# A change to a kernel

A Trainium2 kernel in raw Bass. Each change is traced through the code before it is run; then its result is given, and at the end why.

## The inputs

From the reference program:

~~~python
kernel_name = 'mk_decoder_postln_d4_seqx_r8_7c8a6e'
~~~

The reference program's inputs, by name, type and shape:

~~~text
x: float32 [32, 128, 128]
ctx_512: float32 [32, 77, 64]
L0_attn_Wq: float32 [128, 128]
L0_attn_Wk: float32 [128, 128]
L0_attn_Wv: float32 [128, 128]
L0_attn_Wo: float32 [128, 128]
L0_xattn_Wq: float32 [128, 128]
L0_xattn_bq: float32 [128]
L0_xattn_Wk: float32 [64, 128]
L0_xattn_bk: float32 [128]
L0_xattn_Wv: float32 [64, 128]
L0_xattn_bv: float32 [128]
L0_ffn_Wfc_s: float32 [128, 512]
L0_ffn_bfc_s: float32 [512]
L0_ffn_Wproj_s: float32 [512, 128]
L0_ffn_bproj_s: float32 [128]
L0_ffn_Wr: float32 [128, 8]
L0_ffn_Wfc: float32 [8, 128, 512]
L0_ffn_bfc: float32 [8, 512]
L0_ffn_Wproj: float32 [8, 512, 128]
L0_ffn_bproj: float32 [8, 128]
L1_attn_Wq: float32 [4, 128, 128]
L1_attn_Wk: float32 [4, 128, 128]
L1_attn_Wv: float32 [4, 128, 128]
L1_attn_Wo: float32 [4, 128, 128]
L1_attn_bo: float32 [4, 128]
L1_attn_ln1_g: float32 [4, 128]
L1_attn_ln1_b: float32 [4, 128]
L1_attn_W1: float32 [4, 128, 512]
L1_attn_b1: float32 [4, 512]
L1_attn_W2: float32 [4, 512, 128]
L1_attn_b2: float32 [4, 128]
L1_attn_ln2_g: float32 [4, 128]
L1_attn_ln2_b: float32 [4, 128]
L1_xattn_Wq: float32 [128, 128]
L1_xattn_Wkv: float32 [256, 64]
L1_xattn_Wo: float32 [128, 128]
L1_ffn_gate_w: float32 [8, 128]
L1_ffn_gate_b: float32 [8]
L1_ffn_w0: float32 [8, 256, 128]
L1_ffn_b0: float32 [8, 256]
L1_ffn_w1: float32 [8, 256, 128]
L1_ffn_b1: float32 [8, 256]
L1_ffn_w2: float32 [8, 128, 256]
L1_ffn_b2: float32 [8, 128]
L2_attn_Wq: float32 [128, 128]
L2_attn_bq: float32 [128]
L2_attn_Wk: float32 [128, 128]
L2_attn_bk: float32 [128]
L2_attn_Wv: float32 [128, 128]
L2_attn_bv: float32 [128]
L2_attn_Wo: float32 [128, 128]
L2_attn_bo: float32 [128]
L2_xattn_ln1_g: float32 [128]
L2_xattn_ln1_b: float32 [128]
L2_xattn_ln2_g: float32 [128]
L2_xattn_ln2_b: float32 [128]
L2_xattn_a1_wq: float32 [16, 128, 32]
L2_xattn_a1_wk: float32 [16, 128, 32]
L2_xattn_a1_wv: float32 [16, 128, 32]
L2_xattn_a1_li1_w: float32 [512, 128]
L2_xattn_a1_li1_b: float32 [128]
L2_xattn_a1_lnx_g: float32 [128]
L2_xattn_a1_lnx_b: float32 [128]
L2_xattn_a1_lny_g: float32 [128]
L2_xattn_a1_lny_b: float32 [128]
L2_xattn_a1_ln3_g: float32 [128]
L2_xattn_a1_ln3_b: float32 [128]
L2_xattn_a1_li2_w: float32 [128, 512]
L2_xattn_a1_li2_b: float32 [512]
L2_xattn_a1_li3_w: float32 [512, 128]
L2_xattn_a1_li3_b: float32 [128]
L2_xattn_a2_wq: float32 [16, 128, 32]
L2_xattn_a2_wk: float32 [16, 64, 32]
L2_xattn_a2_wv: float32 [16, 64, 32]
L2_xattn_a2_li1_w: float32 [512, 128]
L2_xattn_a2_li1_b: float32 [128]
L2_xattn_a2_lnx_g: float32 [128]
L2_xattn_a2_lnx_b: float32 [128]
L2_xattn_a2_lny_g: float32 [64]
L2_xattn_a2_lny_b: float32 [64]
L2_xattn_a2_ln3_g: float32 [128]
L2_xattn_a2_ln3_b: float32 [128]
L2_xattn_a2_li2_w: float32 [128, 512]
L2_xattn_a2_li2_b: float32 [512]
L2_xattn_a2_li3_w: float32 [512, 128]
L2_xattn_a2_li3_b: float32 [128]
L2_ffn_weight: float32 [128, 128]
L3_attn_W_q: float32 [128, 128]
L3_attn_b_q: float32 [128]
L3_attn_W_k: float32 [128, 128]
L3_attn_b_k: float32 [128]
L3_attn_W_v: float32 [128, 128]
L3_attn_b_v: float32 [128]
L3_attn_W_o: float32 [128, 128]
L3_attn_b_o: float32 [128]
L3_attn_rel_k_table: float32 [5, 8]
L3_attn_rel_v_table: float32 [5, 8]
L3_xattn_Wq: float32 [128, 128]
L3_xattn_bq: float32 [128]
L3_xattn_Wk: float32 [64, 128]
L3_xattn_bk: float32 [128]
L3_xattn_Wv: float32 [64, 128]
L3_xattn_bv: float32 [128]
L3_ffn_Wq: float32 [128, 128]
L3_ffn_Wk: float32 [128, 128]
L3_ffn_Wv: float32 [128, 128]
L3_ffn_Wo: float32 [128, 128]
L3_ffn_bo: float32 [128]
L3_ffn_Wr: float32 [128, 8]
L3_ffn_We1: float32 [8, 128, 512]
L3_ffn_be1: float32 [8, 512]
L3_ffn_We2: float32 [8, 512, 128]
L3_ffn_be2: float32 [8, 128]
L3_ffn_ln1_g: float32 [128]
L3_ffn_ln1_b: float32 [128]
L3_ffn_ln2_g: float32 [128]
L3_ffn_ln2_b: float32 [128]
~~~

## The kernel

This version passes the check below. Parts that the changes do not touch are left out, as marked.

~~~python
from contextlib import ExitStack
import concourse.bass as bass
from concourse import mybir
F32 = mybir.dt.float32
BF16 = mybir.dt.bfloat16
I32 = mybir.dt.int32
U32 = mybir.dt.uint32
ALU = mybir.AluOpType
ACT = mybir.ActivationFunctionType
AX_X = mybir.AxisListType.X
P = 128
BATCH = 32
CTX_LEN, CTX_DIM = 77, 64
CHAINS = 2
PER = 4
GROUP = CHAINS * PER
GROUPS = BATCH // GROUP
# ... lines 18 to 24 left out
FRONT_ROWS, BACK_ROWS = (0, 1), (2, 3)
POOL_SUMS = (0, 1)
# ... lines 27 to 38 left out
OUTS = {}
# ... lines 40 to 197 left out
    for st in seq:
# ... lines 199 to 230 left out
def routing_steps(route, at, pairs):
    count = at + 1 + pairs
    return [(at, "logits", route)] + [(at + 1 + i, "choose", route) for i in range(pairs)] + \
        [(count, "count", route), (count + 1, "rows", route), (count + 1, "gate", route)] + \
        [(count + i, "number", route) for i in range(4)] + [(count + 4, "divide", route)]
def crossed_steps(name, at):
    return [(at - 3, "x_keys", name), (at - 1, "x_queries", name), (at, "x_scores", name), (at + 1, "x_norm", name),
# ... lines 238 to 244 stand in the diff
    + routing_steps("L0_route", 22, 6),
    "L1_xattn": HEAD + [(13, "squares", "L1_xattn_ln"), (14, "variance", "L1_xattn_ln")] + routing_steps("L1_route", 15, 6),
    "L2_attn": HEAD + [(13, "squares", "L2_attn_ln"), (14, "variance", "L2_attn_ln"), (15, "squares", "L2_ln1"),
# ... lines 248 to 267 left out
def stage_of(name, g, *kinds):
    return next(PARTS[tagged(name, g), kind] for kind in kinds if (tagged(name, g), kind) in PARTS)
class Flow:
    def __init__(self, flow):
# ... lines 272 to 278 stand in the diff
            return st, c, n % PER
        return None
    def due(self, slot):
        out = []
        for v, (st, c) in enumerate(self.visits):
# ... lines 284 to 299 left out
def segments(seq):
    out, combine, norms, prev = [], None, [], None
    for st in seq:
# ... lines 303 to 312 left out
        st["hooks"], st["drained"] = (0, 0, 0, 0) if st.get("D") == 32 else (0, 0, 1), 0 if st.get("linear") else 3
# ... lines 314 to 349 left out
    def made(self, label, key, by=1):
        self.counts[label] = self.counts.get(label, 0) + by
        assert (label, key) not in self.seen, (label, key)
        self.seen[(label, key)] = self.counts[label]
        return self.sem(label), by
    def have(self, label, key):
        assert not self.known or (label, key) in self.known, (label, key)
        return self.sem(label), self.known.get((label, key), 1)
# ... lines 358 to 363 left out
        before = self.tenant.get(i)
# ... lines 365 to 367 left out
    def where(self, tile):
        return self.place[tile]
def decoder(nc, io, known):
# ... lines 371 to 384 left out
    with ExitStack() as ctx:
        def sb(name, shape, dt=F32):
            return ctx.enter_context(nc.sbuf_tensor(name, shape, dt))
# ... lines 388 to 394 stand in the diff
        def W(name, rows=P):
            name, g = untagged(name)
            if name in small_at:
                o, n = small_at[name]
                return small[0:rows, o:o + n]
            slot, o, n = big_at[name, g]
            return slots[slot][0:rows, o:o + n]
# ... lines 402 to 444 left out
        work = sb("work", [P, 2, max(2048, 4 * TOK)])
        probs = [work[:, i, 0:2048].rearrange("p (r j t) -> p r j t", r=4, j=4) for i in range(2)]
        probsT = [sb(f"probsT{i}", [P, 4, 4, P]) for i in range(2)]
        hid = [work[:, c, 0:4 * TOK].rearrange("p (m t) -> p m t", m=4) for c in C]
# ... lines 449 to 458 left out
        diag = [B["y"][c][:, 0:PER * 32].rearrange("p (s i) -> p s i", s=PER) for c in C]
# ... lines 460 to 482 left out
        before = sb("before", [P, P], BF16)
        onesb = sb("onesb", [P, P], BF16)
        back = [sb(f"back{c}", [P, 2, PER, P]) for c in C]
# ... lines 486 to 612 left out
        made, have = ev.made, ev.have
# ... lines 614 to 621 left out
        def turned_by(st, r):
            return "turned_v" if st["post"] or r in VECTOR_TURNS else "turned_s"
# ... lines 624 to 650 left out
        def keyed(st):
            return untagged(st["name"])[0] in KEYED
# ... lines 653 to 663 left out
        def weight(st, n):
            return W(f"{st['name']}_W{n}", CTX_DIM if st["kv"] and n in "kv" else P)
# ... lines 666 to 673 left out
        with nc.Block() as block:
            @block.tensor
            def _(pe):
# ... lines 677 to 681 left out
                def bank(tile, freed_by, kind="flow"):
                    b, before = banks.take(kind, tile, freed_by)
                    if before is not None:
                        pe.wait_ge(*have(*before))
                    return b
                late = [iter(())]
                idle = [0]
                def warm(n, ring="flow"):
                    idle[0] += 1
                    b = bank(("warm", idle[0]), None, ring)
                    for _ in range(n):
                        nc.tensor.matmul(b[:], identb[:], mask["causal"][:].unsqueeze(1).to_broadcast([P, 4, P]),
                                         start=True, stop=True)
                    return b
# ... lines 696 to 722 left out
                def rows_of(st, n, c, src, w, rows, nk, width, ring="flow"):
                    b = bank(("v_raw", n, c), ("v", (n, c)), ring)
                    for s in S:
                        out = b[0:nk, s * width:(s + 1) * width]
                        ins = nc.tensor.matmul(out, src[0:rows, s * nk:(s + 1) * nk], w, start=True, stop=True)
                    ins.then_inc(*made("v_raw", (n, c)))
# ... lines 729 to 840 left out
                                    nc.tensor.matmul(banks.where(("scores", n, c, s, r))[:, 0:J * nk],
                                                     B["q"][c][g32, s * P:(s + 1) * P], km[c][g32, s, 0:J, 0:nk],
                                                     start=not st["mask"], stop=True
                                                     ).then_inc(*made("scores", (n, c, s, r)))
# ... lines 845 to 985 left out
                                    nc.tensor.matmul(banks.where(("keyed", n, c, s, r))[0:nk, j * P:(j + 1) * P], keys, queries,
                                                     start=j == 0 and not st["mask"], stop=False, skip_group_check=True)
# ... lines 988 to 1000 left out
                                ins = nc.tensor.matmul(banks.where(("keyed", n, c, s, r))[0:nk, j * P:(j + 1) * P],
                                                       top_pick[g32, j:j + 1].to_broadcast([32, nk]), topsT[g32, :], start=False, stop=True,
                                                       skip_group_check=True)
                                if j == 3:
                                    ins.then_inc(*made("keyed", (n, c, s, r)))
                    def totals(t, js):
                        c, s = items[t]
                        if js[0] == 0:
                            bank(("summed", n, c, s), ("log_sum", (n, c, s)), "wide")
                            for r in FRONT_ROWS + BACK_ROWS:
                                pe.wait_ge(*have("probsT", (n, c, s, r)))
                        b = banks.where(("summed", n, c, s))
                        for j in js:
                            for r in range(4):
                                g32 = slice(32 * r, 32 * r + 32)
                                if D == 32:
                                    ins = nc.tensor.matmul(b[g32, j * P:(j + 1) * P], average[0:nk, 0:32], probsT[t % 2][0:nk, r, j, :],
                                                           start=True, stop=True)
                                else:
                                    ins = nc.tensor.matmul(b[g32, 0:P], W("head_ones", nk)[:, 24 - 8 * j:56 - 8 * j],
                                                           probsT[t % 2][0:nk, r, j, :], start=j == 0, stop=j == 3)
                        if js[-1] == 3:
                            ins.then_inc(*made("summed", (n, c, s)))
# ... lines 1024 to 1166 left out
                        ins = nc.tensor.matmul(out, cols(B[st["src"]][c], s), W(st["base"] + "_Wr"), start=True,
                                               stop=True)
                    ins.then_inc(*made("logits", (n, c)))
                    yield
                def rows_out(st, c, ring="flow"):
                    n = st["name"]
                    b = bank(("row_raw", n, c), ("row", (n, c)), ring)
                    for s in S:
                        ins = nc.tensor.transpose(cols(b, s), cols(B[st["src"]][c], s), ident[:])
                    ins.then_inc(*made("row_raw", (n, c)))
                def count(st, c, ring):
                    n = st["name"]
                    b = bank(("rank_raw", n, c), ("rank", (n, c)), ring)
                    pe.wait_ge(*have("picked", (n, c)))
                    for s in S:
                        out = b[:, s * EXPERTS:(s + 1) * EXPERTS]
                        for i in range(s + 1):
                            nc.tensor.matmul(out, (onesb if i < s else before)[:], picked[c][:, i, :],
                                             start=(i == 0), stop=(i == s))
                    for s in S:
                        ins = nc.tensor.matmul(b[:, PER * EXPERTS:(PER + 1) * EXPERTS], onesb[:], picked[c][:, s, :],
                                               start=(s == 0), stop=(s == PER - 1))
                    ins.then_inc(*made("rank_raw", (n, c)))
# ... lines 1190 to 1291 left out
                        nc.tensor.matmul(b[:, 0:TOK], tern[:], B[st["src"]][c][:], start=True,
                                         stop=True).then_inc(*made("proj", (st["name"], c)))
# ... lines 1294 to 1306 left out
                            nc.tensor.matmul(banks.where(("scores", n, c, s, r))[:, 0:2 * P], B["q"][c][g32, s * P:(s + 1) * P],
                                             km[c][g32, s, 0:2, :], start=False, stop=True
                                             ).then_inc(*made("scores", (n, c, s, r)))
# ... lines 1310 to 1322 left out
                    def attend(t, n, c, s):
                        b = bank(("attended", n, c, s), ("context", (n, c, s)), "item_out")
                        pe.wait_ge(*have("turned_v", (n, c, s)))
                        pe.wait_ge(*have("v", (n, c)))
                        for j in range(2):
                            for r in range(2):
                                g32 = slice(32 * r, 32 * r + 32)
                                nc.tensor.matmul(b[g32, 0:P], vm16[c][:, s, j, g32], probsT[t % 2][:, r, j, :],
                                                 start=(j == 0), stop=(j == 1))
                        if s == 0:
                            pe.wait_ge(*have("lin_ctx", (n, c)))
                            pe.wait_ge(*have("lin_qTs", (n, c)))
                        nc.tensor.matmul(b[64:P, 64:P], lctx[c][:, s, :], qT[c][:, s * P + 64:(s + 1) * P],
                                         start=True, stop=True).then_inc(*made("attended", (n, c, s)))
# ... lines 1337 to 1354 left out
                            nc.tensor.matmul(b[0:64, 0:TOK], layer_weight(i, g, "W" + a), B["hn"][c][:], start=True, stop=True
                                             ).then_inc(*made(a + "_raw", (n, c)))
# ... lines 1357 to 1436 left out
                def flow(stage, second, then):
                    drain(second)
                    flow = Flow(stage["flow"])
                    item = flow.item
                    def queries_arrived(st, c):
                        n = st["name"]
                        if st["D"] == 32:
                            pe.wait_ge(*have("q", (n, c, 3)))
                            pe.wait_ge(*have("k_copy", (n, c, 3)))
                        else:
                            pe.wait_ge(*have("q", (n, c)))
                            pe.wait_ge(*have("k_masked_s", (n, c, 2)))
                            pe.wait_ge(*have("k_masked_v", (n, c, 3)))
                    def scores_and_keys(t, rows):
                        back = BACK_ROWS if rows == FRONT_ROWS else FRONT_ROWS
# ... lines 1452 to 1454 left out
                        if now:
                            st, c, s = now
                            n, nk = st["name"], st["nk"]
# ... lines 1458 to 1471 stand in the diff
                                n, nk = st["name"], st["nk"]
                                for r in rows:
                                    g32 = slice(32 * r, 32 * r + 32)
                                    b = banks.where(("scores", n, c, s, r))
                                    if st["D"] == 32:
                                        ins = nc.tensor.matmul(b[:, j * nk:(j + 1) * nk], q4[c][g32, j, s * P:(s + 1) * P],
                                                               k4[c][g32, j, s * nk:(s + 1) * nk], start=True, stop=True)
                                        if j == 3:
                                            ins.then_inc(*made("scores", (n, c, s, r)))
                                    elif j == 0:
                                        nc.tensor.matmul(b[:, 0:4 * nk], B["q"][c][g32, s * P:(s + 1) * P],
                                                         km[c][g32, s, :, 0:nk], start=not st["mask"], stop=True
                                                         ).then_inc(*made("scores", (n, c, s, r)))
                            if prev:
                                st, c, s = prev
                                n, nk = st["name"], st["nk"]
                                for r in back:
                                    g32 = slice(32 * r, 32 * r + 32)
                                    if st["D"] == 32:
                                        keys, queries = k4[c][g32, j, s * nk:(s + 1) * nk], q4[c][g32, j, s * P:(s + 1) * P]
                                    else:
                                        keys, queries = km[c][g32, s, j, 0:nk], B["q"][c][g32, s * P:(s + 1) * P]
                                    nc.tensor.matmul(banks.where(("keyed", n, c, s, r))[0:nk, j * P:(j + 1) * P], keys, queries,
# ... lines 1495 to 1501 stand in the diff
                    def shift(st, c, s, rows):
                        n, nk = st["name"], st["nk"]
                        if rows == BACK_ROWS:
                            pe.wait_ge(*have("tops_taken", (n, c, s)))
                        for j in range(4):
                            for r in rows:
                                g32 = slice(32 * r, 32 * r + 32)
                                ins = nc.tensor.matmul(banks.where(("keyed", n, c, s, r))[0:nk, j * P:(j + 1) * P],
                                                       top_pick[g32, j:j + 1].to_broadcast([32, nk]), topsT[g32, :],
# ... lines 1511 to 1522 stand in the diff
                                    ins = nc.tensor.matmul(b[g32, j * P:(j + 1) * P], average[0:nk, 0:32],
                                                           probsT[t % 2][0:nk, r, j, :], start=True, stop=True)
# ... lines 1525 to 1531 stand in the diff
# ... lines 1532 to 1535 left out
                    def attend(t, st, c, s):
                        n, nk = st["name"], st["nk"]
                        b = bank(("attended", n, c, s), ("context", (n, c, s)), "sums")
                        for r in range(4):
                            if st["post"]:
                                pe.wait_ge(*have("kept_v" if r in FRONT_ROWS else "kept_p", (n, c, s, r)))
                            elif not keyed(st):
                                pe.wait_ge(*have(turned_by(st, r), (n, c, s, r)))
# ... lines 1544 to 1555 left out
                        ins.then_inc(*made("attended", (n, c, s)))
# ... lines 1557 to 1563 stand in the diff
                            ins.then_inc(*made("turned", (n, c, s, r)))
                    def source(st, c, which):
                        if which == "q" or not st["kv"]:
# ... lines 1567 to 1573 left out
                    def keys(ts, st, c):
                        n, nk, g = st["name"], st["nk"], st["group"]
                        src = source(st, c, "k")
                        if st["D"] == 32:
                            if ts[0] == 0:
# ... lines 1579 to 1591 stand in the diff
                        n, g = st["name"], st["group"]
# ... lines 1593 to 1604 stand in the diff
                        n, nk, g = st["name"], st["nk"], st["group"]
                        src = source(st, c, "v")
                        if st["D"] == 32:
                            if ts[0] == 0:
# ... lines 1609 to 1627 stand in the diff
                                ins = nc.tensor.matmul(b[:, s * 32 + i * 16:s * 32 + (i + 1) * 16],
                                                       near[c][:, s, (2 + i) * P:(3 + i) * P], W("head_pick"),
                                                       start=True, stop=True)
# ... lines 1631 to 1637 stand in the diff
                                ins = nc.tensor.matmul(b[:, 0:TOK], piece_weight(untagged(n)[0], st["group"], "li1")
                                                       [:, j * P:(j + 1) * P], q4[c][:, j, :], start=(j == 0), stop=(j == 3))
                        else:
                            ins = nc.tensor.matmul(b[:, 0:TOK], weight(st, "o"), B[HEADS_OUT[st["part"]]][c][:],
                                                   start=True, stop=True)
                        ins.then_inc(*made("proj", (n, c)))
# ... lines 1644 to 1650 stand in the diff
                                         ).then_inc(*made("centred", (n, c)))
# ... lines 1652 to 1658 stand in the diff
                    def up(name, st, c):
                        g = st["group"]
                        mlp = stage_of(name, g, "mlp")
                        n = mlp["name"]
# ... lines 1663 to 1675 stand in the diff
                                                   [:, m * P:(m + 1) * P], hidden[m], start=(m == 0), stop=(m == 3))
# ... lines 1677 to 1683 stand in the diff
                    def x_keys(name, st, c):
# ... lines 1685 to 1704 stand in the diff
                            ins = nc.tensor.matmul(b[:, s * CTX_LEN:(s + 1) * CTX_LEN], cols(B["u"][c], s),
                                                   cross_keys[name][c][:, s * CTX_LEN:(s + 1) * CTX_LEN], start=True, stop=True)
# ... lines 1707 to 1720 stand in the diff
                            ins = nc.tensor.matmul(cols(b, s), cross_values[name][c][0:CTX_LEN, s, :],
                                                   cross_turned[name][c][0:CTX_LEN, s, :], start=True, stop=True)
                        ins.then_inc(*made("xout", (n, c)))
                    def logits(name, st, c):
# ... lines 1725 to 1739 stand in the diff
                    def others(slot):
                        for name, of, st, c in flow.due(slot):
                            if name in work:
                                work[name](of, st, c)
                    for t in flow.ticks:
                        now, prev, past = item(t), item(t - 1), item(t - 2)
                        scores_and_keys(t, FRONT_ROWS)
# ... lines 1747 to 1771 stand in the diff
                heads = dict(mha=mha_head, xattn=xattn_head, route=route_head)
                def front(seg, c):
# ... lines 1774 to 1804 left out
            def _(act):
# ... lines 1806 to 1827 left out
                def mha_head(st, c):
# ... lines 1829 to 1844 left out
                    for j in range(0, J, 2):
                        out, keys, sel = masked_keys(st, c, j)
# ... lines 1847 to 1882 left out
                    def invert(t):
                        c, s = items[t]
                        w = 4 if D == 32 else 1
                        out = spreadT[t % 2][:, 0:w, :]
                        if t == 0 and untagged(n)[0] == "L2_a1" and st["group"]:
                            for i in C:
                                act.wait_ge(*have(f"scattered{i}", (tagged("L3_route", st["group"] - 1), i, 1, PER - 1)))
                        if t >= 2:
                            act.wait_ge(*have("context", (n, *items[t - 2])))
                        act.wait_ge(*have("summed", (n, c, s)))
                        nc.scalar.activation(out, banks.where(("summed", n, c, s))[:, 0:w * P].rearrange("p (i t) -> p i t", i=w),
                                             ACT.Ln, scale=float(P) if D == 32 else 1.0).then_inc(*made("log_sum", (n, c, s)))
                        act.wait_ge(*have("log_sum", (n, c, s)))
                        nc.scalar.activation(out, out, ACT.Exp, scale=-1.0).then_inc(*made("inverse", (n, c, s)))
# ... lines 1897 to 2158 left out
                def route(st, second, then):
# ... lines 2160 to 2165 left out
                def experts(st, second, then):
# ... lines 2167 to 2180 left out
                    for k in range(BLOCKS):
# ... lines 2182 to 2189 left out
                        else:
                            for m in range(4):
                                act.wait_ge(*have("hid_raw", (n, k, m)))
                                nc.scalar.activation(hid[k % 2][:, m, 0:ROW_BLOCK], banks.where(("hid_raw", n, k, m))[:, 0:ROW_BLOCK],
                                                     st["act"], bias=E(st, k, "b1")[:, m:m + 1]
                                                     ).then_inc(*made("hid", (n, k, m)))
# ... lines 2196 to 2198 left out
                def linear(st, second, then):
                    drain(second)
                def flow(stage, second, then):
                    drain(second)
                    flow = Flow(stage["flow"])
                    item = flow.item
                    taken = {}
                    def take_tops(st, c, s):
                        n = st["name"]
                        act.wait_ge(*have("tops_turned", (n, c, s)))
                        nc.scalar.activation(topsT[:], banks.where(("tops_turned", n, c, s))[:, 0:P],
                                             ACT.Copy).then_inc(*made("tops_taken", (n, c, s)))
# ... lines 2211 to 2218 left out
                    def exps_keyed(t, st, c, s, rows):
# ... lines 2220 to 2222 left out
                        for r in rows:
                            act.wait_ge(*have("keyed", (n, c, s, r)))
                            nc.scalar.activation(probsT[t % 2][0:nk, r, :, :], banks.where(("keyed", n, c, s, r))[0:nk, :]
                                                 .rearrange("p (j t) -> p j t", j=4),
# ... lines 2227 to 2233 stand in the diff
                            nc.scalar.activation(nearexp[t % 2][:], nearexp[t % 2][:], ACT.Exp
                                                 ).then_inc(*made("near_exp", (n, c, s)))
                        for r in rows:
                            act.wait_ge(*have("row_max", (n, c, s, rows[-1] if st["rel"] else r)))
# ... lines 2238 to 2242 left out
                            ins.then_inc(*made("probs", (n, c, s, r)))
# ... lines 2244 to 2247 left out
                    def invert(t, st, c, s):
                        n = st["name"]
                        w = 4 if st["D"] == 32 else 1
                        out = spreadT[t % 2][:, 0:w, :]
                        routes_done(t, st, c, s)
                        context_made(t - 2)
                        act.wait_ge(*have("summed", (n, c, s)))
                        nc.scalar.activation(out, banks.where(("summed", n, c, s))[:, 0:w * P].rearrange("p (i t) -> p i t", i=w),
                                             ACT.Ln, scale=float(P) if st["D"] == 32 else 1.0
                                             ).then_inc(*made("log_sum", (n, c, s)))
                        act.wait_ge(*have("log_sum", (n, c, s)))
                        nc.scalar.activation(out, out, ACT.Exp, scale=-1.0).then_inc(*made("inverse", (n, c, s)))
# ... lines 2260 to 2275 left out
                    def keys(ts, st, c):
# ... lines 2277 to 2298 left out
                    def values(ts, st, c):
# ... lines 2300 to 2356 left out
                    def x_exps(name, st, c):
# ... lines 2358 to 2363 left out
                        ins.then_inc(*made("xexp", (n, c)))
                    def x_turn(name, st, c):
                        n = tagged(name, st["group"])
                        act.wait_ge(*have("xturned", (n, c)))
                        nc.scalar.activation(cross_turned[name][c][0:CTX_LEN], banks.where(("xturned", n, c))[0:CTX_LEN, 0:TOK]
                                             .rearrange("p (s f) -> p s f", s=PER), ACT.Copy).then_inc(*made("xprobsT", (n, c)))
# ... lines 2370 to 2380 left out
                    work = dict(keys=keys, values=values, centre=centre, squares=squares, variance=deviation, up=gelus,
# ... lines 2382 to 2386 left out
                    for t in flow.ticks:
                        now, prev, past = item(t), item(t - 1), item(t - 2)
# ... lines 2389 to 2392 left out
                        if now and not keyed(now[0]):
# ... lines 2394 to 2399 stand in the diff
                        if prev and keyed(prev[0]):
# ... lines 2401 to 2408 stand in the diff
                heads = dict(mha=mha_head, xattn=xattn_head, route=route_head)
                def front(seg, c):
# ... lines 2411 to 2479 left out
                            V.tensor_scalar(q4[c][:, t, :], banks.where(("q_raw", n, c, t))[:, 0:TOK], scale, None,
                                            ALU.mult).then_inc(*made("q", (n, c, t)))
                            if c:
                                dve.wait_ge(*have("k_raw", (n, c, t)))
                                V.tensor_copy(k4[c][:, t, 0:PER * nk], banks.where(("k_raw", n, c, t))[:, 0:PER * nk]
                                              ).then_inc(*made("k_copy_v", (n, c, t)))
# ... lines 2486 to 2538 left out
                        V.tensor_copy(diag[c], banks.where(("diag_raw", n, c))[:, 0:PER * 32]
                                      .rearrange("p (s i) -> p s i", s=PER)).then_inc(*made("diag", (n, c)))
# ... lines 2541 to 2562 left out
                            V.tensor_reduce(rowmax[t % 2][:, 4 * r:4 * r + 4], banks.where(("scores", n, c, s, r))[:, 0:4 * nk]
                                            .rearrange("p (j k) -> p j k", j=4), AX_X, ALU.max,
                                            negate=True).then_inc(*made("row_max", (n, c, s, r)))
# ... lines 2566 to 2668 left out
                            V.tensor_reduce(m[:, 4 * r:4 * r + J], banks.where(("scores", n, c, s, r))[:, 0:J * nk]
                                            .rearrange("p (j k) -> p j k", j=J), AX_X, ALU.max,
                                            negate=True).then_inc(*made("row_max", (n, c, s, r)))
# ... lines 2672 to 2809 left out
                            V.tensor_reduce(m[:, 4 * r:4 * r + 2], banks.where(("scores", n, c, s, r))[:, 0:2 * P]
                                            .rearrange("p (j k) -> p j k", j=2), AX_X, ALU.max,
                                            negate=True).then_inc(*made("row_max", (n, c, s, r)))
                    def invert(t, n, c, s):
                        dve.wait_ge(*have("probs", (n, c, s, 1)))
                        total, inv = (x[t % 2][:].rearrange("p (r j) -> p r j", r=4)[:, 0:2, 0:2] for x in (expsum, inverse))
                        link(V.reciprocal(inv, total))
                        if visit_item(t - 2):
                            dve.wait_ge(*have("wide_turned", visit_item(t - 2)))
                        V.tensor_copy(spread[t % 2][:, 0, 0:64].rearrange("p (r j d) -> p r j d", r=2, j=2),
                                      inv.unsqueeze(3).to_broadcast([P, 2, 2, 16])).then_inc(*made("wide", (n, c, s)))
# ... lines 2821 to 2831 left out
                        V.tensor_copy(probsT[t % 2][:, 0:2, 0:2, :], banks.where(("turned", n, c, s))[:]
                                      .rearrange("p (r j t) -> p r j t", r=2, j=2)).then_inc(*made("turned_v", (n, c, s)))
# ... lines 2834 to 2839 left out
                        V.tensor_scalar(km[c][0:64, :, 1, :], banks.where(("k_raw", n, c))[0:64, 0:TOK]
                                        .rearrange("p (s t) -> p s t", s=PER), W("mask16", 64)[:, 1:2], None, ALU.mult
                                        ).then_inc(*made("k_masked_v", (n, c, 1)))
# ... lines 2843 to 2886 left out
                        V.scalar_tensor_tensor(stream_of[g, c], banks.where(("proj", n, c))[:, 0:TOK], W(f"L1_{i}_bo"),
                                               layer_input(g, c, i), ALU.add, ALU.add).then_inc(*made("residual", (n, c)))
# ... lines 2889 to 2896 left out
                        V.scalar_tensor_tensor(y, b, W(f"L1_{i}_b2"), y, ALU.add, ALU.add).then_inc(*made("acc_taken", (n, c)))
                        dve.wait_ge(*have("acc_taken", (n, c)))
                        V.tensor_tensor(B[f"x{g}"][c][:], y, B[f"x{g}"][c][:], ALU.add).then_inc(*made("residual", (n, c)))
# ... lines 2900 to 2935 left out
                        V.tensor_scalar(B[a][c][:, 0:N], banks.where((a + "_raw", n, c))[:, 0:N], W(f"{n}_b{a}"), None,
                                        ALU.add).then_inc(*made(a, (n, c)))
# ... lines 2938 to 3933 left out
~~~

## The check

Each version is built for the chip and then run in the instruction-level simulator with its race detector on. The run must end, and the outputs must be finite and agree with the reference within bounds. A version can fail by a data race, a semaphore race, a deadlock, NaN or inf, wrong values, a read of memory that it has not written, or a refusal by the build. The simulator fills memory that was never written with NaN and refuses most reads of bytes that still belong to an earlier tile.

## Change 1, to the kernel above

~~~diff
--- before.py
+++ after.py
@@ -238,7 +238,7 @@
             (at + 2, "x_turn", name), (at + 3, "x_out", name), (at + 4, "squares", name + "_ln"),
             (at + 5, "variance", name + "_ln")]
 HEAD = [(-6, "keys", None), (-5, "queries", None), (-4, "values", None), (12, "out", None)]
-WIDE_HEAD = [(-6, "keys", (0, 1)), (-5, "keys", (2, 3)), (-4, "values", (0, 1)), (-3, "queries", (0, 1)),
+WIDE_HEAD = [(-7, "keys", (0, 1)), (-6, "keys", (2, 3)), (-5, "values", (0, 1)), (-3, "queries", (0, 1)),
              (-2, "queries", (2, 3)), (-1, "values", (2, 3)), (12, "out", None)]
 STEPS = {
     "L0_attn": HEAD + [(13, "centre", "L0_attn_ln"), (14, "variance", "L0_attn_ln")] + crossed_steps("L0_xattn", 16)
@@ -272,7 +272,7 @@
         self.flow = flow
         self.visits = [(stage_of(name, g, "mha"), c) for name, g, c in flow_visits(flow)]
         last = max(slot for name, _, _ in flow_visits(flow)[-1:] for slot, _, _ in STEPS[name])
-        self.ticks = range(-3, PER * (len(self.visits) - 1) + last // 2 + 1)
+        self.ticks = range(-4, PER * (len(self.visits) - 1) + last // 2 + 1)
     def item(self, n):
         if 0 <= n < PER * len(self.visits):
             st, c = self.visits[n // PER]
@@ -388,7 +388,7 @@
         psum = [ctx.enter_context(nc.psum_tensor(f"bank{i}", [P, 512], F32)) for i in range(8)]
         banks = Banks(psum, {"flow": range(8), "scores": (0, 1, 2, 3), "turned": (4, 5), "attend": (6,), "wide": (7,),
                              "head": (4, 5), "first": (0, 1, 2), "second": (3, 4, 5),
-                             "front": (0, 1), "back": (2, 3), "sums": (4,), "rows": (5,), "work": (6, 7),
+                             "round": (0, 1, 2, 3, 6, 7), "sums": (4,), "rows": (5,),
                              "item_scores": (0, 1), "item_turned": (2,), "item_out": (3,), "layer": (4, 5, 6, 7)})
         small = sb("small", [P, small_cols])
         slots = [sb(f"slot{i}", [P, slot_cols]) for i in range(SLOTS)]
@@ -1458,14 +1458,14 @@
                             if s == 0 and rows == FRONT_ROWS:
                                 queries_arrived(st, c)
                             for r in rows:
-                                b = bank(("scores", n, c, s, r), ("row_max" if keyed(st) else "probs", (n, c, s, r)), "front")
+                                b = bank(("scores", n, c, s, r), ("row_max" if keyed(st) else "probs", (n, c, s, r)), "round")
                                 if st["mask"]:
                                     nc.tensor.matmul(b[:, 0:4 * nk], identb[:], mask[st["mask"]][:].unsqueeze(1)
                                                      .to_broadcast([P, 4, P]), start=True, stop=False)
                         if prev:
                             st, c, s = prev
                             for r in back:
-                                bank(("keyed", st["name"], c, s, r), ("probsT", (st["name"], c, s, r)), "back")
+                                bank(("keyed", st["name"], c, s, r), ("probsT", (st["name"], c, s, r)), "round")
                         for j in range(4):
                             if now:
                                 st, c, s = now
@@ -1495,7 +1495,7 @@
                                                      start=j == 0, stop=False, skip_group_check=True)
                     def turn_tops(st, c, s):
                         n = st["name"]
-                        b = bank(("tops_turned", n, c, s), ("tops_taken", (n, c, s)), "work")
+                        b = bank(("tops_turned", n, c, s), ("tops_taken", (n, c, s)), "round")
                         pe.wait_ge(*have("tops", (n, c, s)))
                         nc.tensor.matmul(b[:, 0:P], tops[:], identb[:], start=True, stop=True
                                          ).then_inc(*made("tops_turned", (n, c, s)))
@@ -1511,12 +1511,14 @@
                                                        start=False, stop=True, skip_group_check=True)
                                 if j == 3:
                                     ins.then_inc(*made("keyed", (n, c, s, r)))
-                    def totals(t, st, c, s):
+                    def totals(t, st, c, s, js):
                         n, nk = st["name"], st["nk"]
-                        b = bank(("summed", n, c, s), ("log_sum", (n, c, s)), "rows")
-                        for r in FRONT_ROWS + BACK_ROWS:
-                            pe.wait_ge(*have("probsT", (n, c, s, r)))
-                        for j in range(4):
+                        if js[0] == 0:
+                            bank(("summed", n, c, s), ("log_sum", (n, c, s)), "rows")
+                            for r in FRONT_ROWS + BACK_ROWS:
+                                pe.wait_ge(*have("probsT", (n, c, s, r)))
+                        b = banks.where(("summed", n, c, s))
+                        for j in js:
                             for r in range(4):
                                 g32 = slice(32 * r, 32 * r + 32)
                                 if st["D"] == 32:
@@ -1525,7 +1527,8 @@
                                 else:
                                     ins = nc.tensor.matmul(b[g32, 0:P], W("head_ones", nk)[:, 24 - 8 * j:56 - 8 * j],
                                                            probsT[t % 2][0:nk, r, j, :], start=j == 0, stop=j == 3)
-                        ins.then_inc(*made("summed", (n, c, s)))
+                        if js[-1] == 3:
+                            ins.then_inc(*made("summed", (n, c, s)))
                     def turn_spread(t, st, c, s):
                         n = st["name"]
                         b = bank(("wide_turned", n, c, s), ("wide_taken", (n, c, s)), "rows")
@@ -1557,7 +1560,7 @@
                     def turn(t, st, c, s, rows):
                         n, nk = st["name"], st["nk"]
                         for r in rows:
-                            b = bank(("turned", n, c, s, r), (turned_by(st, r), (n, c, s, r)), "back")
+                            b = bank(("turned", n, c, s, r), (turned_by(st, r), (n, c, s, r)), "round")
                             pe.wait_ge(*have("probs", (n, c, s, r)))
                             for j in range(4):
                                 ins = nc.tensor.transpose(b[0:nk, j * P:(j + 1) * P], probs[t % 2][:, r, j, 0:nk], ident[:])
@@ -1579,13 +1582,13 @@
                                 weights_here(st, c, "_qk")
                             rows = P if st["kv"] == "hn2" else CTX_DIM
                             for t in ts:
-                                b = bank(("k_raw", n, c, t), ("k_copy", (n, c, t)), "work")
+                                b = bank(("k_raw", n, c, t), ("k_copy", (n, c, t)), "round")
                                 nc.tensor.matmul(b[:, 0:PER * nk], piece_weight(untagged(n)[0], g, "wk")[0:rows, t * P:(t + 1) * P],
                                                  src, start=True, stop=True).then_inc(*made("k_raw", (n, c, t)))
                             return
                         for which in ("k", "ks") if st["rope"] else ("k",):
                             freed = "k" if st["rope"] else "k_masked_s"
-                            b = bank((which + "_raw", n, c), (freed, (n, c) if freed != "k_masked_s" else (n, c, 2)), "work")
+                            b = bank((which + "_raw", n, c), (freed, (n, c) if freed != "k_masked_s" else (n, c, 2)), "round")
                             nc.tensor.matmul(b[:, 0:PER * nk], weight(st, which), src, start=True, stop=True
                                              ).then_inc(*made(which + "_raw", (n, c)))
                     def queries(ts, st, c):
@@ -1593,12 +1596,12 @@
                         src = source(st, c, "q")
                         if st["D"] == 32:
                             for t in ts:
-                                b = bank(("q_raw", n, c, t), ("q", (n, c, t)), "work")
+                                b = bank(("q_raw", n, c, t), ("q", (n, c, t)), "round")
                                 nc.tensor.matmul(b[:, 0:TOK], piece_weight(untagged(n)[0], g, "wq")[:, t * P:(t + 1) * P],
                                                  src, start=True, stop=True).then_inc(*made("q_raw", (n, c, t)))
                             return
                         for which in ("q", "qs") if st["rope"] else ("q",):
-                            b = bank((which + "_raw", n, c), ("q", (n, c)), "work")
+                            b = bank((which + "_raw", n, c), ("q", (n, c)), "round")
                             nc.tensor.matmul(b[:, 0:TOK], weight(st, which), src, start=True, stop=True
                                              ).then_inc(*made(which + "_raw", (n, c)))
                     def values(ts, st, c):
@@ -1609,19 +1612,19 @@
                                 weights_here(st, c, "_vo")
                             rows = P if st["kv"] == "hn2" else CTX_DIM
                             for t in ts:
-                                b = bank(("v_raw", n, c, t), ("v", (n, c, t)), "work")
+                                b = bank(("v_raw", n, c, t), ("v", (n, c, t)), "round")
                                 nc.tensor.matmul(b[0:nk, :], src[0:rows, t * nk:(t + 1) * nk],
                                                  piece_weight(untagged(n)[0], g, "wv")[0:rows], start=True, stop=True
                                                  ).then_inc(*made("v_raw", (n, c, t)))
                             return
-                        rows_of(st, n, c, src, weight(st, "v"), CTX_DIM if st["kv"] else P, nk, P, "work")
+                        rows_of(st, n, c, src, weight(st, "v"), CTX_DIM if st["kv"] else P, nk, P, "round")
                         if st["rel"]:
-                            b = bank(("vT_raw", n, c), ("vT", (n, c)), "work")
+                            b = bank(("vT_raw", n, c), ("vT", (n, c)), "round")
                             nc.tensor.matmul(b[:, 0:TOK], weight(st, "v"), src, start=True, stop=True
                                              ).then_inc(*made("vT_raw", (n, c)))
                     def diagonals(_, st, c):
                         n = st["name"]
-                        b = bank(("diag_raw", n, c), ("diag", (n, c)), "work")
+                        b = bank(("diag_raw", n, c), ("diag", (n, c)), "round")
                         pe.wait_ge(*have("near_prod", (n, c)))
                         for s in S:
                             for i in range(2):
@@ -1631,7 +1634,7 @@
                         ins.then_inc(*made("diag_raw", (n, c)))
                     def output(_, st, c):
                         n = st["name"]
-                        b = bank(("proj", n, c), ("residual", (n, c)), "work")
+                        b = bank(("proj", n, c), ("residual", (n, c)), "round")
                         pe.wait_ge(*have("context", (n, c, PER - 1)))
                         if st["D"] == 32:
                             for j in range(4):
@@ -1644,7 +1647,7 @@
                     def centre(norm, st, c):
                         norm = stage_of(norm, st["group"], "norm")
                         n, (rows, w) = norm["name"], extent(norm)
-                        b = bank(("centred", n, c), ("centre_taken", (n, c)), "work")
+                        b = bank(("centred", n, c), ("centre_taken", (n, c)), "round")
                         pe.wait_ge(*input_of(norm["after"], c))
                         nc.tensor.matmul(b[0:rows, 0:w], (center if rows == P else center64)[:],
                                          spot(norm["src"], st["group"], c)[0:rows, 0:w], start=True, stop=True
@@ -1652,7 +1655,7 @@
                     def variance(norm, st, c):
                         norm = stage_of(norm, st["group"], "norm")
                         n, (rows, w) = norm["name"], extent(norm)
-                        b = bank(("variance", n, c), ("log_var", (n, c)), "work")
+                        b = bank(("variance", n, c), ("log_var", (n, c)), "round")
                         pe.wait_ge(*have("squared", (n, c)))
                         nc.tensor.matmul(b[0:rows, 0:w], average[0:rows, 0:rows], B["sq"][c][0:rows, 0:w],
                                          start=True, stop=True).then_inc(*made("variance", (n, c)))
@@ -1663,13 +1666,13 @@
                         weights_here(mlp, c, "")
                         pe.wait_ge(*input_of(mlp["after"], c))
                         for m in range(4):
-                            b = bank(("hid_raw", n, c, m), ("hid", (n, c, m)), "work")
+                            b = bank(("hid_raw", n, c, m), ("hid", (n, c, m)), "round")
                             nc.tensor.matmul(b[:, 0:TOK], piece_weight(untagged(st["name"])[0], g, "li2")[:, m * P:(m + 1) * P],
                                              B["u"][c][:], start=True, stop=True).then_inc(*made("hid_raw", (n, c, m)))
                     def down(name, st, c):
                         g = st["group"]
                         n = tagged(name, g)
-                        b = bank(("proj", n, c), ("acc_taken", (n, c)), "work")
+                        b = bank(("proj", n, c), ("acc_taken", (n, c)), "round")
                         for m in range(4):
                             pe.wait_ge(*have("hid", (n, c, m)))
                             ins = nc.tensor.matmul(b[:, 0:TOK], piece_weight(untagged(st["name"])[0], g, "li3")
@@ -1677,7 +1680,7 @@
                         ins.then_inc(*made("proj", (n, c)))
                     def ternary(name, st, c):
                         linear = stage_of(name, st["group"], "linear")
-                        b = bank(("proj", linear["name"], c), ("residual", (linear["name"], c)), "work")
+                        b = bank(("proj", linear["name"], c), ("residual", (linear["name"], c)), "round")
                         pe.wait_ge(*input_of(linear["after"], c))
                         nc.tensor.matmul(b[:, 0:TOK], tern[:], B[linear["src"]][c][:], start=True, stop=True
                                          ).then_inc(*made("proj", (linear["name"], c)))
@@ -1685,20 +1688,20 @@
                         g = st["group"]
                         n, ctx_g = tagged(name, g), B[f"ctx{g}"][c]
                         pe.wait_ge(*input_of(("ctx_loaded", tagged(str(st["part"]), g)), c))
-                        b = bank(("k_raw", n, c), ("k", (n, c)), "work")
+                        b = bank(("k_raw", n, c), ("k", (n, c)), "round")
                         nc.tensor.matmul(b[:, 0:CTOK], W(name + "_Wk", CTX_DIM), ctx_g[:], start=True, stop=True
                                          ).then_inc(*made("k_raw", (n, c)))
-                        rows_of(None, n, c, ctx_g, W(name + "_Wv", CTX_DIM), CTX_DIM, CTX_LEN, P, "work")
+                        rows_of(None, n, c, ctx_g, W(name + "_Wv", CTX_DIM), CTX_DIM, CTX_LEN, P, "round")
                     def x_queries(name, st, c):
                         crossed = stage_of(name, st["group"], "xattn")
                         n = crossed["name"]
                         pe.wait_ge(*input_of(crossed["after"], c))
-                        b = bank(("q_raw", n, c), ("q", (n, c)), "work")
+                        b = bank(("q_raw", n, c), ("q", (n, c)), "round")
                         nc.tensor.matmul(b[:, 0:TOK], W(name + "_Wq"), B[crossed["src"]][c][:], start=True, stop=True
                                          ).then_inc(*made("q_raw", (n, c)))
                     def x_scores(name, st, c):
                         n = tagged(name, st["group"])
-                        b = bank(("xscores", n, c), ("xexp", (n, c)), "work")
+                        b = bank(("xscores", n, c), ("xexp", (n, c)), "round")
                         pe.wait_ge(*have("q", (n, c)))
                         pe.wait_ge(*have("k", (n, c)))
                         for s in S:
@@ -1707,14 +1710,14 @@
                         ins.then_inc(*made("xscores", (n, c)))
                     def x_turn(name, st, c):
                         n = tagged(name, st["group"])
-                        b = bank(("xturned", n, c), ("xprobsT", (n, c)), "work")
+                        b = bank(("xturned", n, c), ("xprobsT", (n, c)), "round")
                         pe.wait_ge(*have("xprobs", (n, c)))
                         for s in S:
                             ins = nc.tensor.transpose(b[0:CTX_LEN, s * P:(s + 1) * P], cross_probs[c][:, s, :], ident[:])
                         ins.then_inc(*made("xturned", (n, c)))
                     def x_out(name, st, c):
                         n = tagged(name, st["group"])
-                        b = bank(("xout", n, c), ("residual", (n, c)), "work")
+                        b = bank(("xout", n, c), ("residual", (n, c)), "round")
                         pe.wait_ge(*have("xprobsT", (n, c)))
                         pe.wait_ge(*have("v", (n, c)))
                         for s in S:
@@ -1725,15 +1728,15 @@
                         routed = stage_of(name, st["group"], "route")
                         n = routed["name"]
                         pe.wait_ge(*input_of(routed["after"], c))
-                        b = bank(("logits", n, c), ("logits_in", (n, c)), "work")
+                        b = bank(("logits", n, c), ("logits_in", (n, c)), "round")
                         for s in S:
                             ins = nc.tensor.matmul(b[:, s * EXPERTS:(s + 1) * EXPERTS], cols(B[routed["src"]][c], s),
                                                    W(routed["base"] + "_Wr"), start=True, stop=True)
                         ins.then_inc(*made("logits", (n, c)))
                     def ranks(name, st, c):
-                        count(stage_of(name, st["group"], "route"), c, "work")
+                        count(stage_of(name, st["group"], "route"), c, "round")
                     def rows(name, st, c):
-                        rows_out(stage_of(name, st["group"], "route"), c, "work")
+                        rows_out(stage_of(name, st["group"], "route"), c, "round")
                     work = dict(keys=keys, queries=queries, values=values, diagonals=diagonals, out=output, centre=centre,
                                 variance=variance, up=up, down=down, linear=ternary, x_keys=x_keys, x_queries=x_queries,
                                 x_scores=x_scores, x_turn=x_turn, x_out=x_out, logits=logits, count=ranks, rows=rows)
@@ -1747,25 +1750,28 @@
                         if prev and keyed(prev[0]):
                             turn_tops(*prev)
                         if past and keyed(past[0]):
-                            totals(t - 2, *past)
+                            totals(t - 2, *past, (0, 1))
                         if past and not keyed(past[0]):
                             turn_spread(t - 2, *past)
+                            attend(t - 2, *past)
                         if prev and keyed(prev[0]):
                             shift(*prev, BACK_ROWS)
-                        if past:
-                            attend(t - 2, *past)
+                        if past and keyed(past[0]):
+                            totals(t - 2, *past, (2, 3))
                         if prev and not keyed(prev[0]):
                             turn(t - 1, *prev, FRONT_ROWS)
                         if not (now or prev or past):
-                            warm(6, "front")
+                            warm(6, "round")
                         others(2 * t)
                         scores_and_keys(t, BACK_ROWS)
                         if prev and keyed(prev[0]):
                             shift(*prev, FRONT_ROWS)
+                        if past and keyed(past[0]):
+                            attend(t - 2, *past)
                         if prev and not keyed(prev[0]):
                             turn(t - 1, *prev, BACK_ROWS)
                         if not (now or prev or past):
-                            warm(6, "back")
+                            warm(6, "round")
                         others(2 * t + 1)
                     step(then)
                     step(then)
@@ -2227,7 +2233,7 @@
                                                  ACT.Exp).then_inc(*made("probsT", (n, c, s, r)))
                     def exps(t, st, c, s, rows):
                         n, nk = st["name"], st["nk"]
-                        if rows == FRONT_ROWS:
+                        if rows == FRONT_ROWS and item(t - 2) and item(t - 2)[0]["post"]:
                             attended(t - 2)
                         if st["rel"] and rows == BACK_ROWS:
                             act.wait_ge(*have("near_shift", (n, c, s)))
@@ -2394,6 +2400,8 @@
                             exps(t, *now, FRONT_ROWS)
                         if prev and keyed(prev[0]):
                             exps_keyed(t - 1, *prev, BACK_ROWS)
+                        if past and keyed(past[0]):
+                            invert(t - 2, *past)
                         others(2 * t)
                         if now and not keyed(now[0]):
                             exps(t, *now, BACK_ROWS)
@@ -2401,8 +2409,6 @@
                             exps_keyed(t - 1, *prev, FRONT_ROWS)
                         if prev and not keyed(prev[0]):
                             untangle(t - 1, *prev, FRONT_ROWS + BACK_ROWS)
-                        if past and keyed(past[0]):
-                            invert(t - 2, *past)
                         others(2 * t + 1)
                     step(then)
                     step(then)
~~~

### Trace

1. The hunks in order.
- `WIDE_HEAD`: keys move to slots -7 and -6, the first values to -5.
- `self.ticks` starts at -4.
- Rings "front" (0,1), "back" (2,3) and "work" (6,7) become "round" (0,1,2,3,6,7). "sums" stays 4 and "rows" stays 5.
- Scores, keyed, tops_turned, turned and every projection take from "round".
- `totals` gains `js`: take and waits at `js[0] == 0`, increment at `js[-1] == 3`.
- PE tick: keyed totals run as (0,1), then shift BACK, then (2,3). Keyed attend moves after `shift(*prev, FRONT_ROWS)`. Non-keyed attend stays in the first half. Warm takes "round".
- ACT: `attended(t - 2)` in `exps` now runs only where item t-2 is "post". `invert(t - 2)` moves before `others(2 * t)`.

2. Slot -7 with `others(2 * t + 1)` gives t = -4, and the new range starts at -4. For a wide stage at visit 0, keys (0,1) would run at tick -4 odd, keys (2,3) at tick -3 even, values (0,1) at tick -3 odd. Nothing is dropped. At t = -4, `item(-4)`, `item(-5)` and `item(-6)` are None, so warm runs twice, on two "round" banks.

3. Do earlier keys overwrite `k4[c]` while it is read? Visit v shares c with visit v-2, if the chains alternate. The last item of v-2 is 4(v-2)+3 = 4v-5. Its keyed matmuls run as prev at tick 4v-4, the last in `scores_and_keys(t, BACK_ROWS)`. The new keys for v are in `others(8v-7)`, the end of that same tick. The k_copy write waits for k_raw, a later PE matmul. The Trainium skill's TensorE page says matmuls start and end in program order, so the reads are over. Closed for this order of chains.

4. Do values at -5 overwrite v too early? Item 4v-5 is attended at tick 4v-3. Keyed attend now stands in that tick's second half, before `others(2t+1)` = slot 8v-5. The v copy waits for v_raw, issued after attend. The move lands just after the last read.

5. Is the split of `totals` sound? The (0,1) call takes bank 5 and waits for four probsT. The (2,3) call finds the bank through `banks.where`. No other "rows" take lies between: `turn_spread` is for non-keyed past only. For D=32, each j writes its own columns with start and stop. Otherwise j=0 starts and j=3 stops on `b[g32, 0:P]`. The shift between writes round banks, whose accumulation bits are separate from bank 5. `summed` is incremented once, on the last matmul.

6. Does the earlier ACT invert block? At tick t ACT runs exps_keyed(t-1, BACK), then waits for summed(t-2). PE makes summed after shift(t-1, BACK), before `others(2t)`. The totals need probsT of t-2: its BACK and FRONT rows were both exponentiated in tick t-1. Bank 5 is freed by log_sum(t-3) from tick t-1. No cycle.

7. Without `attended(t - 2)`, can exps(t) overwrite `probs[t % 2]` under a reader? The transposes of a non-keyed t-2 ran on PE in tick t-1. exps(t) waits for row_max(t), which needs scores(t) from tick t. PE finishes in order, so the transposes are done. Post items keep their wait.
And probsT? `untangle(t-1)` needs turned(t-1), issued after attend(t-3). exps_keyed(t-1) needs keyed(t-1), completed by a shift in tick t, while attend(t-3) stood in tick t-1. The ordering holds through PE. The DVE reads of the exponent sums stand in left-out lines.

8. Keyed ring order: sF0, sF1, kB2, kB3, tops, k projections, sB2, sB3, kF0, kF1, more projections. With k=0, sB2 goes six takes back to a previous-tick take. With k=1 it returns to sF0, freed by row_max(t, 0), which DVE can make from scores already issued. kB2 and kB3 are freed by exps_keyed BACK, which ACT runs before its others. tops needs only take_tops. `up` takes four banks, each freed by hid, whose input is issued at once. Every printed producer precedes the take on PE.

9. Non-keyed order: sF0, sF1, tF0, tF1, k projections, sB2, sB3, tB2, tB3. Does any take wait on its own future? tF0 is freed by `turned_by(st, 0)`. If that is `turned_s`, ACT makes it in `untangle(t-1)`, after exps(t, BACK), which needs scores(t, BACK). sB3 reuses tF0's bank when k = 3, and sB2 when k = 4. With k ≤ 2 neither does, and tB2 may take it with scores already out.
Slot residues mod 8 for L0 are variance 14, logits 22 and rows 30, all even and equal mod 8. Four visits of L0 in one flow would give k=3 beside live items. A "rel" stage has two takes in values at -2 and one variance at 14, also k=3. The hazard holds only where that stage is non-keyed and row 0 is turned by ACT. KEYED, VECTOR_TURNS, flow_visits and the other STEPS are left out, so the cycle is not established.

10. Does the later keyed attend form a cycle with DVE? With k ≥ 3, kF1 may reuse a projection bank freed by DVE's others(2t). If DVE waited for attended(t-2) ahead of those others, PE and DVE would block. The DVE flow loop is left out; the printed lines fix no such order.

11. Does a bank change hands unguarded? `bank` waits on the previous tenant's release whichever ring is used, through `banks.take` and `self.tenant.get(i)`. Scores in keyed stages are released by row_max, their only printed reader; turned, keyed and projections by their consumers. So a shared ring gives no PSUM overlap. SBUF and PSUM allocations do not grow.

12. Weighing: no certain fault follows from the printed lines. The riskiest place is the single ring with `untangle` after exps(t, BACK); a failure there would be a deadlock. For the removed ACT wait, `act.wait_ge(*have("row_max", ...))` closes the probs hazard. The moved slots fall immediately after the last reads. The forecast is a pass, with deadlock as the main alternative.

Verdict before the run: it passes the check (chance of passing: 62 in 100).

### Result

The version passed the check. It also gave the right result on a Trainium2 chip.

## Why change 1 passed

A near version deadlocked:

~~~text
DeadlockException: Deadlock detected!
simulate(): machine quiescent with 21 timeline(s) still parked — deadlock:
  core 0 I-18745: parked on SemWait { wait: SyncWait { sync_type: semaphore, id: 171, ant_name: Some("probs"), wait_mode: sem_ge_imm, wait_value: Some(449), wait_reg: None }, receive_overhead_ns: 29 }
  core 0 I-37373: parked on SemWait { wait: SyncWait { sync_type: semaphore, id: 107, ant_name: Some("attended"), wait_mode: sem_ge_imm, wait_value: Some(239), wait_reg: None }, receive_overhead_ns: 4 }
[cut]
~~~

From that version to this one:

~~~diff
--- before.py
+++ after.py
@@ -2234,5 +2234,5 @@
                     def exps(t, st, c, s, rows):
                         n, nk = st["name"], st["nk"]
-                        if rows == FRONT_ROWS:
+                        if rows == FRONT_ROWS and item(t - 2) and item(t - 2)[0]["post"]:
                             attended(t - 2)
                         if st["rel"] and rows == BACK_ROWS:
~~~

The easiest place to break is ACT waiting for PE's attend while PE is held ahead of that attend by a bank that ACT must free. Keyed attend now stands after `scores_and_keys(t, BACK_ROWS)`, and scores for a non-keyed item hold their "round" bank until `probs`.

With `past` keyed, `prev` keyed and `now` non-keyed, the takes are two scores, two keyed, one tops_turned, then projections. With no projection the second BACK scores take is the seventh, and with one projection the first is; the seventh take returns to the first FRONT scores bank. PE then needs the `probs` that `exps(t, *now, FRONT_ROWS)` makes. The near version first ran `attended(t - 2)`, whose increment PE issues only later.

This version waits only if `item(t - 2)[0]["post"]`. The near run parked on `probs` at 449 and `attended` at 239, as such a cycle would. The message names no engine or item, so this combination of items is likely, not shown.

The omitted wait is not needed for `probs[t % 2]`: a non-keyed item t-2's transposes precede item t's scores on PE, and exps waits for `row_max`; a keyed item t-2 that is not "post" does not use `probs`. The Trainium skill's TensorE page states that matmuls start and complete in program order. The deciding rule comes from the code: an engine must not wait, ahead of its own instruction that frees a bank, for work queued behind that bank.

The trace in hindsight. The forecast was right. Step 7 decided it: for non-keyed items the narrowed wait leaves `probs` ordered through the transposes, scores and `row_max`. Its gap is what the old wait did: it was weighed only as protection for probs and probsT, never as half of a cycle. Step 9 counted reuse of the bank of tF0, but not of the first scores bank, which the second BACK scores take reaches at one projection there and the first BACK scores take at two. Step 10 tested the moved attend against DVE, not ACT. The pass settles the deadlock doubts in steps 9 and 10 for these inputs. Steps 3, 7, 9 and 10 rested partly on left-out lines: chain order, exponent-sum reads, KEYED, VECTOR_TURNS and the DVE loop.

To carry over. When PSUM rings are merged and a producer moves later in one engine's order, check every wait on that producer in the engine that frees the ring's banks, including ticks where keyed and non-keyed items may meet.
